# A change to a kernel

A Trainium2 kernel in raw Bass. Each change is traced through the code before it is run; then its result is given, and at the end why.

## The inputs

From the reference program:

~~~python
kernel_name = 'mk_vit_tower_d1_tok_img768_r4_1944f4'
~~~

The reference program's inputs, by name, type and shape:

~~~text
x: float32 [32, 3, 96, 96]
L0_tok_ln1_g: float32 [768]
L0_tok_ln1_b: float32 [768]
L0_tok_Wl: float32 [768, 192]
L0_tok_bl: float32 [192]
L0_tok_ln2_g: float32 [192]
L0_tok_ln2_b: float32 [192]
L0_attn_W_qkv: float32 [192, 576]
L0_attn_b_qkv: float32 [576]
L0_attn_W_out: float32 [192, 192]
L0_attn_b_out: float32 [192]
L0_ffn_w_router: float32 [192, 8]
L0_ffn_wi: float32 [8, 192, 768]
L0_ffn_wo: float32 [8, 768, 192]
~~~

## The kernel

This version passes the check below. Parts that the changes do not touch are left out, as marked.

~~~python
from contextlib import ExitStack
import concourse.bass as bass
from concourse import mybir
ALU = mybir.AluOpType
ACT = mybir.ActivationFunctionType
AX = mybir.AxisListType
F32 = mybir.dt.float32
F32R = mybir.dt.float32r
BF16 = mybir.dt.bfloat16
P = 128
B, C_IN, IMG = 32, 3, 96
PATCH = 16
SIDE = IMG // PATCH
T = SIDE * SIDE
N = B * T
NT = N // P
D_PATCH = PATCH * PATCH * C_IN
KJ = D_PATCH // P
D = 192
DH = D // 2
DT = D - P
HEADS, HD = 12, 16
H6 = DH // HD
HG = HEADS // H6
H3 = 3
G3 = HEADS // H3
PAIRS = B // 2
QROWS = 64 + T
NE = 8
GROUPS = 8
S = N // GROUPS
CAP = max(int(2 * 1.25 * S / NE), 4)
SLOTS = GROUPS * CAP
FF = 768
FM = FF // P
GP = GROUPS // 2
PS = 2 * CAP
PTOK = 2 * S
SHIFT = P - (2 * P - S)
ROWS = B // 2 * SIDE
QI = 8
NQ = B // QI
CHUNK = QI * T
QP = QI // 2
EPS = 1e-5
NEG = -1e30
LG = 256
LATE = NQ // 4 * 3 * QP - 1
assert all((LATE + i - 4 + 1) * 2 * T >= (i + 1) * P for i in range(NT))
assert SHIFT == S - P and NT == GROUPS + 1 and ROWS == DH
TABLES = 16 + NT
R_LSH, R_PICK2, R_SLOTBF = 2, 11, 21
def build(nc, x, ln1_g, ln1_b, Wl, bl, ln2_g, ln2_b, W_qkv, b_qkv, W_out, b_out, w_router, wi, wo, out, taps=None):
    v_dram = nc.dram_tensor("v_scratch", (N, D), F32, kind="Internal").ap()
    with ExitStack() as ctx:
        def sb(name, shape, dt=F32, where=ctx):
            return where.enter_context(nc.sbuf_tensor(name, shape, dt))
        def sem(name):
            return ctx.enter_context(nc.semaphore(name))
        bank = [ctx.enter_context(nc.psum_tensor(f"bank{i}", [P, 512], F32)) for i in range(8)]
# ... lines 61 to 65 left out
        minus_half = sb("minus_half", [P, NT])
# ... lines 67 to 71 left out
        moments = sb("moments", [P, NT, 2])
        rstd = sb("rstd", [P, NT])
        wr_sb = sb("wr_sb", [DH, 2, NE])
        wout_sb = sb("wout_sb", [DH, 2, D])
        bout_bc = sb("bout_bc", [P, D])
# ... lines 77 to 79 left out
        before = sb("before", [P, NT, P], BF16)
# ... lines 81 to 103 left out
            k_tmp = sb("k_tmp", [DH, 3, CHUNK], where=r2)
# ... lines 105 to 108 left out
            k_diag = sb("k_diag", [DH, 2, HG, H6, CHUNK], where=r2)
# ... lines 110 to 113 left out
            head_rows = sb("head_rows", [DH, H6], where=r2)
# ... lines 115 to 123 left out
                pmom = sb("pmom", [ROWS, 2, SIDE, 2], where=r4)
# ... lines 125 to 164 left out
        wl_in, aff_in, bias_in, wq_in, wo_in, bqk_in = sem("wl_in"), sem("aff_in"), sem("bias_in"), sem("wq_in"), sem("wo_in"), sem("bqk_in")
        wi_in = [sem(f"wi_in{i}") for i in range(2)]
        consts, vones, tables, scratch = sem("consts"), sem("vones"), sem("tables"), sem("scratch")
        bank_set = sem("bank_set")
        pstat_done, pmom_done, prstd_done, pshift_done, pnorm_act, pnorm_dve = (sem(s) for s in ("pstat_done", "pmom_done", "prstd_done", "pshift_done", "pnorm_act", "pnorm_dve"))
        pt_made, pt_act, pt_dve = sem("pt_made"), sem("pt_act"), sem("pt_dve")
        emb_made, emb_out = sem("emb_made"), sem("emb_out")
        st_done, mo_done, var_done, rstd_done = sem("st_done"), sem("mo_done"), sem("var_done"), sem("rstd_done")
        centred, norm_done, gain_done = sem("centred"), sem("norm_done"), sem("gain_done")
        aT_made, aT_done = sem("aT_made"), sem("aT_done")
        v_made, v_out, v_stored, v_loaded, v_ready = sem("v_made"), sem("v_out"), [sem(f"v_stored{i}") for i in range(3)], [sem(f"v_loaded{i}") for i in range(2)], sem("v_ready")
        masks = sem("masks")
        qk_made, q_out, k_out, k_ready = sem("qk_made"), sem("q_out"), sem("k_out"), sem("k_ready")
        sc_made, sm_masked, sm_max, sm_shift, p_done = sem("sc_made"), sem("sm_masked"), sem("sm_max"), sem("sm_shift"), sem("p_done")
        pT_made, pT_done, o_made, rs_done, o_done, oT_made, oT_done = (sem(s) for s in ("pT_made", "pT_done", "o_made", "rs_done", "o_done", "oT_made", "oT_done"))
        wout_made, res1 = sem("wout_made"), sem("res1")
        lg_made, route, ex_done, prio_made, slotT_made, slotT_done, ahi_done, alo_done = (sem(s) for s in ("lg_made", "route", "ex_done", "prio_made", "slotT_made", "slotT_done", "ahi_done", "alo_done"))
        d01_done, disp_made, ein_act, ein_dve, gate_made, gate_done = (sem(s) for s in ("d01_done", "disp_made", "ein_act", "ein_dve", "gate_made", "gate_done"))
        whi_done, wlo_done = sem("whi_done"), sem("wlo_done")
# ... lines 184 to 186 left out
        def y_bank(e, q, k):
            return bank[(6, 0, 2, 6)[q] + k if e == NE - 1 else 6 + k]
        LAST_BANKS = (4, 5, 0, 1)
        BATCHES = [range(0, 4), range(4, NT)]
        LN_SETS = [("emb", t, BATCHES[t]) for t in range(2)]
        ctx.enter_context(nc.allow_non_contiguous_dma("row-sized runs"))
        block = ctx.enter_context(nc.Block())
        def patch_unit(u):
            t, w, j = u // (2 * KJ), u // KJ % 2, u % KJ
            src = bank[u % 4][:, 0:3 * ROWS].rearrange("p (w r) -> p w r", w=3)
            dst = pT[:, j, t * ROWS * SIDE:(t + 1) * ROWS * SIDE].rearrange("p (r w) -> p w r", w=SIDE)[:, 3 * w:3 * w + 3, :]
            gain, bias = (v[:, j % 2, j // 2:j // 2 + 1] for v in (g1_sb, b1_sb))
            return src, dst, gain, bias
        @block.sync
        def _(sp):
            xv = x.rearrange("(t b) c (h q) w -> t c b h (q w)", t=2, q=PATCH)
            for t in range(2):
                for c in range(C_IN):
                    sp.dma_start(xin[:, t, c * PATCH:(c + 1) * PATCH, :, :], xv[t, c]).then_inc(x_in[t][c], 16)
                if t == 0:
                    sp.dma_start(wl_sb[:], Wl.rearrange("(f n c) e -> n f c e", f=2, c=C_IN)).then_inc(wl_in, 16)
            for dst, src in ((bl_bc, bl), (g2_bc, ln2_g), (b2_bc, ln2_b), (bv_bc, b_qkv[2 * D:3 * D])):
                sp.dma_start(dst[:], src.rearrange("(o n) -> o n", o=1).to_broadcast([P, D])).then_inc(bias_in, 16)
            for i in range(2):
                sp.dma_start(bqk_sb[:, i, :], b_qkv[i * D:(i + 1) * D].rearrange("(g p) -> p g", g=HG)).then_inc(bqk_in, 16)
            sp.dma_start(wqkv_sb[:], W_qkv.rearrange("(k p) n -> p k n", k=2)).then_inc(wq_in, 16)
            sp.dma_start(wout_sb[:], W_out.rearrange("(k p) n -> p k n", k=2)).then_inc(wo_in, 16)
            sp.dma_start(wr_sb[:], w_router.rearrange("(k p) n -> p k n", k=2)).then_inc(wo_in, 16)
            sp.dma_start(bout_bc[:], b_out.rearrange("(o n) -> o n", o=1).to_broadcast([P, D])).then_inc(wo_in, 16)
            def store_values(tiles):
                for i in tiles:
                    sp.wait_ge(v_out, i + 1)
                    sp.dma_start(v_dram[i * P:(i + 1) * P, :], v_sb[:, i % 3, :]).then_inc(v_stored[i % 3], 16)
            def load_values(q):
                for i in range(-(-q * CHUNK // P), -(-(q + 1) * CHUNK // P)):
                    sp.wait_ge(v_stored[i % 3], 16 * (i // 3 + 1))
                if q >= 1:
                    sp.wait_ge(v_ready, q)
                vq = v_dram[q * CHUNK:(q + 1) * CHUNK, :].rearrange("(b k) d -> k b d", k=T)
                for r in range(H3):
                    sp.dma_start(v_rep[r * T:(r + 1) * T, :, :], vq).then_inc(v_loaded[q % 2], 16)
            store_values(range(3))
            load_values(0)
            store_values(range(3, NT))
            for q in range(1, NQ):
                load_values(q)
            sp.wait_ge(tables, TABLES)
            for e in range(NE):
                if e >= 2:
                    sp.wait_ge(wlo_done, 2 * (e - 1))
                sp.dma_start(wi_raw[:, e % 2, 0, :], wi[e, 0:P, :]).then_inc(wi_in[e % 2], 16)
                for r in range(2):
                    sp.dma_start(wi_raw[r * DT:(r + 1) * DT, e % 2, 1, :], wi[e, P:D, :]).then_inc(wi_in[e % 2], 16)
                sp.dma_start(wo_raw[:, e % 2, :, :], wo[e].rearrange("(m p) d -> p m d", m=FM)).then_inc(wi_in[e % 2], 16)
            for i in range(NT):
                sp.wait_ge(fin_done, i + 1)
                sp.dma_start(out[i * P:(i + 1) * P, :], a[:, i, :]).then_inc(out_sent, 16)
            sp.wait_ge(out_sent, 16 * NT)
            if taps:
                for nm, ap in taps.items():
                    src = locals_[nm]
                    sp.dma_start(ap, src[:]).then_inc(out_sent, 16)
                sp.wait_ge(out_sent, 16 * (NT + len(taps)))
        locals_ = dict(h=h, a=a, aT=aT, qT=qT, oT=oT, gate=gate, slot=slot, slotT=slotT, y_acc=y_acc, pT=pT, k_diag=k_diag, v_diag=v_diag, ein_hi=ein_hi, probs=probs, sm=sm)
        @block.gpsimd
        def _(gp):
# ... lines 253 to 312 left out
            gp.iota(slot_no[:], pattern=[[64, 2], [1, CAP]], base=1, channel_multiplier=0, allow_small_or_imprecise_dtypes=True).then_inc(tables, 1)
            gp.iota(slot_of_row[:], pattern=[[0, 1]], base=1, channel_multiplier=1, allow_small_or_imprecise_dtypes=True).then_inc(tables, 1)
            gp.memset(second_row[:], 64.0 - CAP).then_inc(tables, 1)
            gp.wait_ge(tables, 9)
            gp.tensor_tensor(ones[:], row_ge[:], col_ge[:], ALU.subtract).then_inc(tables, 1)
            gp.affine_select(out=prev_tile[:], in_=prev_tile[:], compare_op=ALU.is_gt, fill=0.0, base=0,
                             pattern=[[SHIFT, NT], [-1, P]], channel_multiplier=0).then_inc(tables, 1)
            gp.affine_select(out=next_tile[:], in_=next_tile[:], compare_op=ALU.is_ge, fill=0.0, base=0,
                             pattern=[[-SHIFT, NT], [1, P]], channel_multiplier=0).then_inc(tables, 1)
            gp.tensor_copy(parity[:], row_ge[:, :, 0]).then_inc(tables, 1)
            gp.affine_select(out=second_row[:], in_=second_row[:], compare_op=ALU.is_ge, fill=0.0, base=-CAP,
                             pattern=[[0, 1]], channel_multiplier=1).then_inc(tables, 1)
            patch_rstd(1)
            gp.wait_ge(tables, 14)
            gp.tensor_tensor(col_ge[:], ones[:], ones[:], ALU.mult).then_inc(scratch, 1)
            gp.wait_ge(scratch, 2)
            gp.tensor_scalar(same[:], col_ge[:], -1.0, 1.0, ALU.mult, ALU.add).then_inc(scratch, 1)
            gp.wait_ge(scratch, 3)
            gp.affine_select(out=before[:], in_=same[:], compare_op=ALU.is_gt, fill=0.0, base=0,
                             pattern=[[0, NT], [1, P]], channel_multiplier=-1).then_inc(tables, 1)
            gp.tensor_tensor(slot_of_row[:], slot_of_row[:], second_row[:], ALU.add).then_inc(tables, 1)
            for t in range(NT):
                scale, off = (64.0, 0.0) if t % 2 else (-64.0, 64.0)
                gp.tensor_scalar(parity[:, t:t + 1], parity[:, t:t + 1], scale, off, ALU.mult, ALU.add).then_inc(tables, 1)
            for n in range(4):
                tiles = BATCHES[n // 2]
                lo, hi = tiles[0], tiles[-1] + 1
                gp.wait_ge(mo_done, [4, 8, 13, 18][n])
                gp.tensor_scalar(rstd[:, lo:hi], moments[:, lo:hi, 1], EPS, None, ALU.add).then_inc(var_done, 1)
                gp.wait_ge(var_done, n + 1)
                gp.tensor_tensor(rstd[:, lo:hi], rstd[:, lo:hi], minus_half[:, lo:hi], ALU.pow).then_inc(rstd_done, 1)
                if n == 1:
                    for b in range(2 * QI):
                        gp.tensor_copy(v_diag[:, b, :, :, HD], own_head[:, None, :].to_broadcast([H3 * T, G3, H3])).then_inc(vones, 1)
            for q in range(NQ):
                if q >= 2:
                    gp.wait_ge(sc_made, QP * (q - 1))
                for g in range(HG):
                    n = q * HG + g
                    gp.wait_ge(k_out, n + 1)
                    gp.tensor_tensor(k_diag[:, q % 2, g, :, :], k_tmp[:, n % 3, None, :].to_broadcast([DH, H6, CHUNK]),
                                     head_rows[:, :, None].to_broadcast([DH, H6, CHUNK]), ALU.mult).then_inc(k_ready, 1)
                if q >= 2:
                    gp.wait_ge(o_made, QP * (q - 1))
                gp.wait_ge(v_loaded[q % 2], 16 * H3 * (q // 2 + 1))
                for b in range(QI):
                    ins = gp.tensor_tensor(v_diag[:, q % 2 * QI + b, :, :, 0:HD],
                                           v_rep[:, b, :].rearrange("p (g h d) -> p g h d", g=G3, h=H3),
                                           own_head[:, None, :, None].to_broadcast([H3 * T, G3, H3, HD]), ALU.mult)
                ins.then_inc(v_ready, 1)
            def split_up(e):
                s = e % 2
                gp.wait_ge(whi_done, 2 * e + 1)
                gp.tensor_tensor(wi_lo[:, s, :, :], wi_raw[:, s, :, :], wi_hi[:, s, :, :].bitcast(F32), ALU.subtract).then_inc(wlo_done, 1)
            def split_down(e):
                s = e % 2
                gp.wait_ge(whi_done, 2 * e + 2)
                gp.tensor_tensor(wo_lo[:, s, :, :], wo_raw[:, s, :, 0:P], wo_hi[:, s, :, 0:P].bitcast(F32), ALU.subtract)
                gp.tensor_tensor(wo_hi[:, s, :, D:2 * P], wo_raw[:, s, :, P:D], wo_hi[:, s, :, P:D].bitcast(F32), ALU.subtract).then_inc(wlo_done, 1)
            for i in range(NT):
                gp.wait_ge(mo_done, 2 * NT + i + 1)
                gp.tensor_scalar(rstd[:, i:i + 1], moments[:, i, 1:2], EPS, None, ALU.add).then_inc(var_done, 1)
                gp.wait_ge(var_done, 4 + i + 1)
                gp.tensor_tensor(rstd[:, i:i + 1], rstd[:, i:i + 1], minus_half[:, i:i + 1], ALU.pow).then_inc(rstd_done, 1)
                if i == 1:
                    split_up(0)
                if i == 2:
                    split_down(0)
                if i == 4:
                    split_up(1)
# ... lines 383 to 392 left out
        def _(act):
            act.dma_start(g1_sb[:], ln1_g.rearrange("(f n c) -> n f c", f=2, c=C_IN)).then_inc(aff_in, 16)
            act.dma_start(b1_sb[:], ln1_b.rearrange("(f n c) -> n f c", f=2, c=C_IN)).then_inc(aff_in, 16)
            def patch_norm_act(t):
                act.wait_ge(pshift_done, 2 * t + 2)
                if t:
                    act.wait_ge(pt_made, 2 * KJ * t)
                for w in range(SIDE // 2, SIDE):
                    act.activation(xn[:, w, :].rearrange("p (r e) -> p r e", e=PATCH), xin[:, t, :, w, :], ACT.Identity,
                                   bias=pshift[:, t, w:w + 1], scale=prstd[:, t, w:w + 1]).then_inc(pnorm_act, 1)
            def patches_out(t, w):
                for u in range(KJ * (2 * t + w), KJ * (2 * t + w + 1), 2):
                    src, dst, gain, bias = patch_unit(u)
                    act.wait_ge(pt_made, u + 1)
                    act.activation(dst, src, ACT.Identity, bias=bias, scale=gain).then_inc(pt_act, 1)
            act.wait_ge(consts, 8)
            act.activation(act_warm[:], minus_half[:, 0:1], ACT.Identity)
            act.wait_ge(aff_in, 32)
            patch_norm_act(0)
            patches_out(0, 0)
            patches_out(0, 1)
            patch_norm_act(1)
            patches_out(1, 0)
            patches_out(1, 1)
            def transposed_out(i):
                act.wait_ge(aT_made, i + 1)
                act.activation(aT[:, :, i * P:(i + 1) * P], bank[6 + i % 2][0:DH, 0:2 * P].rearrange("p (k n) -> p k n", k=2),
                               ACT.Copy).then_inc(aT_done, 1)
            for i in BATCHES[0]:
                transposed_out(i)
            act.wait_ge(bqk_in, 32)
            def key_out(n):
                act.wait_ge(qk_made, 2 * n + 2)
                if n >= 3:
                    act.wait_ge(k_ready, n - 2)
                act.activation(k_tmp[:, n % 3, :], bank[7][0:DH, 0:CHUNK], ACT.Identity,
                               bias=bqk_sb[:, 1, n % HG:n % HG + 1]).then_inc(k_out, 1)
            def round_up_weights(e):
                s = e % 2
                act.wait_ge(wi_in[s], 16 * 4 * (e // 2 + 1))
                if e >= 2:
                    act.wait_ge(up_made, FM * (e - 1))
                act.activation(wi_hi[:, s, :, :], wi_raw[:, s, :, :], ACT.Copy).then_inc(whi_done, 1)
            def round_down_weights(e):
                s = e % 2
                if e >= 2:
                    act.wait_ge(down_made, e - 1)
                act.activation(wo_hi[:, s, :, 0:D], wo_raw[:, s, :, :], ACT.Copy).then_inc(whi_done, 1)
            def late_transposed(i):
                act.wait_ge(aT_made, NT + i + 1)
                act.activation(aT[:, :, i * P:(i + 1) * P], bank[7][0:DH, 0:2 * P].rearrange("p (k n) -> p k n", k=2), ACT.Copy).then_inc(aT_done, 1)
            for n in range(HG):
                key_out(n)
            for i in BATCHES[1]:
                transposed_out(i)
            for step in range(PAIRS + 4):
                p = step - 1
                if 0 <= p < PAIRS:
                    act.wait_ge(sm_shift, p + 1)
                    if p >= 2:
                        act.wait_ge(pT_made, p - 1)
                    act.activation(probs[:, p % 2, :, :], sm[:, p % 2, :, :], ACT.Exp, scale=HD ** -0.5).then_inc(p_done, 1)
                p = step - 2
                if 0 <= p < PAIRS:
# ... lines 457 to 459 left out
                    act.activation(probsT[:, p % 2, :, :], bank[2 + p % 2][0:H3 * T, 0:G3 * QROWS].rearrange("p (g q) -> p g q", g=G3),
                                   ACT.Copy).then_inc(pT_done, 1)
                p = step - 4
                if 0 <= p < PAIRS:
# ... lines 464 to 490 left out
            def eo_high(e):
                for r in range(2):
                    act.wait_ge(eo_made, 2 * e + r + 1)
                    if e >= 1:
                        act.wait_ge(y_made, 2 * GP * e)
                    if e == 0 and r == 0:
                        act.wait_ge(gate_done, 1)
                    for q in (2 * r, 2 * r + 1):
                        act.activation(eo_split[:, q, 0:D], bank[4 + r][0:PS, q % 2 * D:(q % 2 + 1) * D], ACT.Copy,
                                       scale=gate_slot[:, GP * e + q:GP * e + q + 1]).then_inc(eohi_done, 1)
            for e in range(NE):
# ... lines 502 to 515 left out
                for k in range(2):
                    act.activation(eoT[:, k, :], bank[2 + k][:, 0:SLOTS], ACT.Copy).then_inc(eoT_done, 1)
            eo_high(NE - 1)
        @block.tensor
        def _(pe):
            pe.wait_ge(consts, 12)
            pe.wait_ge(bank_set, 3)
            def embed(i):
                for j in range(KJ):
                    mm = pe.matmul(bank[(4 + i) % 8][:, 0:D], pT[:, j, i * P:(i + 1) * P], wl_sb[:, j % 2, j // 2, :],
                                   start=(j == 0), stop=(j == KJ - 1))
                mm.then_inc(emb_made, 1)
            for t in range(2):
                for v in range(2 * KJ):
                    u = 2 * KJ * t + v
                    j, w = v % KJ, v // KJ
                    if j == 0:
                        pe.wait_ge((pnorm_dve, pnorm_act)[w], SIDE // 2 * (t + 1))
                    if u >= 4:
                        pe.wait_ge(pt_act if u % 2 == 0 else pt_dve, (u - 4) // 2 + 1)
                    for k in range(3):
                        src = xn[:, 3 * w + k, j * P:(j + 1) * P]
                        mm = pe.transpose(bank[u % 4][:, k * ROWS:(k + 1) * ROWS], src, identity[0:ROWS, 0:ROWS])
                    mm.then_inc(pt_made, 1)
                pe.wait_ge(pt_act, KJ * (t + 1))
                pe.wait_ge(pt_dve, KJ * (t + 1))
                pe.wait_ge(wl_in, 16)
                for i in BATCHES[t]:
                    if i >= 8:
                        pe.wait_ge(emb_out, i - 7)
                    embed(i)
            def transpose_norm(i):
                pe.wait_ge(norm_done, [*range(4 + 1, 8 + 1), *range(13 + 1, 18 + 1)][i])
                if i >= 2:
                    pe.wait_ge(aT_done, i - 1)
                if i == 4:
                    pe.wait_ge(q_out, HG)
                    pe.wait_ge(k_out, HG)
                for k in range(2):
                    mm = pe.transpose(bank[6 + i % 2][0:DH, k * P:(k + 1) * P], a[:, i, k * DH:(k + 1) * DH], identity[:])
                mm.then_inc(aT_made, 1)
            def values(i):
                pe.wait_ge(aT_done, i + 1)
                if i == 0:
                    pe.wait_ge(wq_in, 16)
                if i >= 2:
                    pe.wait_ge(v_out, i - 1)
                for k in range(2):
                    mm = pe.matmul(bank[4 + i % 2][:, 0:D], aT[:, k, i * P:(i + 1) * P], wqkv_sb[:, k, 2 * D:3 * D], start=(k == 0), stop=(k == 1))
                mm.then_inc(v_made, 1)
            def project(n):
                q, g = n // HG, n % HG
                for i in range(2):
                    if n == 0:
                        pe.wait_ge(aT_done, len(BATCHES[0]))
                    else:
                        pe.wait_ge(k_out if i else q_out, n)
                    if n == HG:
                        pe.wait_ge(aT_done, NT)
# ... lines 575 to 583 left out
            def late_project(i):
                if i == 0:
                    pe.wait_ge(wo_in, 48)
                    pe.wait_ge(q_out, HG * NQ)
                    pe.wait_ge(k_out, HG * NQ)
                pe.wait_ge(oT_done, min(PAIRS, -(-(i + 1) * P // (2 * T))))
                if i:
                    pe.wait_ge(res1, i)
                for k in range(2):
                    mm = pe.matmul(bank[6][:, 0:D], oT[0:DH, k, i * P:(i + 1) * P], wout_sb[:, k, :], start=(k == 0), stop=(k == 1))
                mm.then_inc(wout_made, 1)
            def late_transpose(i):
                pe.wait_ge(norm_done, 2 * NT + i + 1)
                if i:
                    pe.wait_ge(aT_done, NT + i)
                for k in range(2):
                    mm = pe.transpose(bank[7][0:DH, k * P:(k + 1) * P], a[:, i, k * DH:(k + 1) * DH], identity[:])
                mm.then_inc(aT_made, 1)
            def logits(i):
                pe.wait_ge(aT_done, NT + i + 1)
                for k in range(2):
                    mm = pe.matmul(bank[7][:, LG + i * NE:LG + (i + 1) * NE], aT[:, k, i * P:(i + 1) * P], wr_sb[:, k, :], start=(k == 0), stop=(k == 1))
                mm.then_inc(lg_made, 1)
# ... lines 607 to 612 left out
            for step in range(PAIRS + 4):
                p = step
                if p < PAIRS:
                    if p % QP == 0:
                        pe.wait_ge(q_out, HG * (p // QP + 1))
                        pe.wait_ge(k_ready, HG * (p // QP + 1))
                    if p >= 2:
                        pe.wait_ge(sm_masked, p - 1)
                    for b in range(2):
                        tok = (2 * p + b) % QI * T
                        s = p // QP % 2
                        for g in range(HG):
                            mm = pe.matmul(bank[p % 2][64 * b:64 * b + T, g * H6 * T:(g + 1) * H6 * T], qT[:, s, g, tok:tok + T],
                                           k_diag[:, s, g, :, tok:tok + T], start=True, stop=True)
                    mm.then_inc(sc_made, 1)
                if step % QP < HG and step // QP + 1 < NQ:
                    project((step // QP + 1) * HG + step % QP)
# ... lines 630 to 639 left out
                if 0 <= p < PAIRS:
                    pe.wait_ge(pT_done, p + 1)
                    if p % QP == 0:
                        pe.wait_ge(v_ready, p // QP + 1)
                    if p == 0:
                        pe.wait_ge(v_out, NT)
                        pe.wait_ge(vones, 2 * QI)
                    if p >= 1:
                        pe.wait_ge(o_done, p)
# ... lines 649 to 708 left out
            def gates_to_slots(q):
                for e in range(NE):
                    n = 2 * (GP * e + q)
                    mm = pe.matmul(bank[6][0:PS, n:n + 2], gate_rows[:, e, q * PS:(q + 1) * PS], sum_halves[:, e, :], start=True, stop=True)
                mm.then_inc(gate_made, 1)
            def transpose_out(e):
                pe.wait_ge(eoT_done, 2 * e + 2)
                for r in range(2):
                    pe.wait_ge(comb_done, GP * (e + 1))
                    for gg in range(2):
                        rows = slice((2 * r + gg) * PS, (2 * r + gg + 1) * PS)
                        pe.transpose(bank[4 + r][0:PS, gg * D:gg * D + P], eoT[:, 0, rows], identity[:])
                        mm = pe.matmul(bank[4 + r][0:PS, gg * D + P:(gg + 1) * D], eoT[:, 1, rows], fold[:], start=True, stop=True)
                    mm.then_inc(eo_made, 1)
            def slots_bc(e, q):
                n = GP * e + q
                if e == 0 and q == 0:
                    pe.wait_ge(slotT_done, 2)
                if q >= 2:
                    pe.wait_ge(comb_done, n - 1)
                elif e >= 1:
                    pe.wait_ge(eolo_done, GP * e)
                    pe.wait_ge(eohi_done, GP * e)
                pe.matmul(bank[4 + q % 2][0:PS, 0:PTOK], pick[:, e, :], slotT[:, q * PTOK:(q + 1) * PTOK], start=True, stop=True).then_inc(bc_made, 1)
# ... lines 733 to 781 left out
                    def tail_columns():
                        return pe.matmul(bank[3][:, 0:SLOTS], wo_hi[:, s, m, P:2 * P], hid_hi[:, m, :], start=(m == 0), stop=(m == FM - 1))
# ... lines 784 to 796 left out
            def back_to_tokens(i):
                pe.wait_ge(y_done, 2 * GP * (NE - 1) + 2 * -(-(i + 1) * P // PTOK))
                if i >= 4:
                    pe.wait_ge(fin_done, i - 3)
                elif i < 2:
                    pe.wait_ge(eolo_done, GP * NE)
                b = LAST_BANKS[i % 4]
                pe.transpose(bank[b][:, 0:P], y_acc[:, 0, i * P:(i + 1) * P], identity[:])
                mm = pe.matmul(bank[b][:, P:D], y_acc[:, 1, i * P:(i + 1) * P], fold[:], start=True, stop=True)
                mm.then_inc(yt_made, 1)
# ... lines 807 to 814 left out
        def _(dve):
            def normalize(i, src, dst, n):
                dve.tensor_scalar(dst, src, moments[:, i, 0:1], rstd[:, i:i + 1], ALU.subtract, ALU.mult).then_inc(norm_done, 1)
            def statistics(tiles, n0):
                for n, i in enumerate(tiles):
                    dve.bn_stats(stats[:, i, :], h[:, i, :]).then_inc(st_done, 1)
                for n, i in enumerate(tiles):
                    dve.wait_ge(st_done, n0 + n + 1)
                    dve.bn_aggr(moments[:, i, :], stats[:, i, :]).then_inc(mo_done, 1)
            def channel_stats(t, c, ws):
                for w in ws:
                    if w == ws[0]:
                        dve.wait_ge(x_in[t][c], 16)
                    dve.bn_stats(pstats[:, t, w, c, :], xin[:, t, c * PATCH:(c + 1) * PATCH, w, :]).then_inc(pstat_done, 1)
            def patch_moments(t, ws):
                for w in ws:
                    dve.wait_ge(pstat_done, SIDE * (C_IN * t + 2) + w + 1)
                    dve.bn_aggr(pmom[:, t, w, :], pstats[:, t, w, :, :]).then_inc(pmom_done, 1)
            def patch_norm(t):
                dve.wait_ge(prstd_done, 4 * t + 2)
                if t:
                    dve.wait_ge(pt_made, KJ * (2 * t - 1))
                dve.wait_ge(pmom_done, SIDE * t + SIDE // 2)
                for w in range(SIDE // 2):
                    dve.tensor_scalar(xn[:, w, :].rearrange("p (r e) -> p r e", e=PATCH), xin[:, t, :, w, :], pmom[:, t, w, 0:1], prstd[:, t, w:w + 1], ALU.subtract, ALU.mult).then_inc(pnorm_dve, 1)
            def add_bias(i):
                dve.wait_ge(emb_made, i + 1)
                dve.tensor_tensor(h[:, i, :], bank[(4 + i) % 8][:, 0:D], bl_bc[:], ALU.add).then_inc(emb_out, 1)
            def embedded(t, between):
# ... lines 844 to 858 left out
                for n in range(w):
                    between(2, n)
                dve.wait_ge(rstd_done, 2 * t + 2)
                for n, i in enumerate(tiles):
                    normalize(i, h[:, i, :], a[:, i, :], 0)
                    between(3, n)
            def value_out(i):
                dve.wait_ge(v_made, i + 1)
                if i >= 3:
                    dve.wait_ge(v_stored[i % 3], 16 * (i // 3))
                dve.tensor_tensor(v_sb[:, i % 3, :], bank[4 + i % 2][:, 0:D], bv_bc[:], ALU.add).then_inc(v_out, 1)
            def query_out(n):
                q, g = n // HG, n % HG
                if n == 0:
                    dve.wait_ge(bqk_in, 32)
                dve.wait_ge(qk_made, 2 * n + 1)
                if q >= 2:
                    dve.wait_ge(sc_made, QP * (q - 1))
                dve.tensor_scalar(qT[:, q % 2, g, :], bank[6][0:DH, 0:CHUNK], bqk_sb[:, 0, g:g + 1], None, ALU.add).then_inc(q_out, 1)
            def patch_out(u):
                src, dst, gain, bias = patch_unit(u)
                dve.wait_ge(pt_made, u + 1)
                dve.tensor_scalar(dst, src, gain, bias, ALU.mult, ALU.add).then_inc(pt_dve, 1)
            for i in (0, 1, 4):
                dve.memset(bank[i][:], 1.0).then_inc(bank_set, 1)
            left, right = range(0, SIDE // 2), range(SIDE // 2, SIDE)
            for c in range(C_IN):
                for ws in (left, right):
                    channel_stats(0, c, ws)
                    if c == C_IN - 1:
                        patch_moments(0, ws)
            patch_norm(0)
            dve.wait_ge(aff_in, 32)
            for n, u in enumerate(range(1, 2 * KJ, 2)):
                patch_out(u)
                channel_stats(1, n // 2, (left, right)[n % 2])
                if n // 2 == C_IN - 1:
                    patch_moments(1, (left, right)[n % 2])
            patch_norm(1)
            for u in range(2 * KJ + 1, 4 * KJ, 2):
                patch_out(u)
            dve.wait_ge(bias_in, 64)
            for i in BATCHES[0]:
                add_bias(i)
            embedded(0, lambda stage, n: add_bias(4 + n) if stage == 2 else None)
            add_bias(NT - 1)
            def first_values_and_queries(stage, n):
                todo = {(0, 2): (value_out, 0), (0, 4): (value_out, 1), (1, 2): (value_out, 2), (1, 4): (value_out, 3),
                        (2, 0): (query_out, 0), (3, 1): (query_out, 1)}
                if (stage, n) in todo:
                    f, k = todo[stage, n]
                    f(k)
            embedded(1, first_values_and_queries)
            for i in BATCHES[1]:
                value_out(i)
            def late_residual(i):
                dve.wait_ge(wout_made, i + 1)
                dve.wait_ge(gain_done, i + 1)
                dve.tensor_tensor(h[:, i, :], bank[6][:, 0:D], h[:, i, :], ALU.add).then_inc(res1, 1)
                dve.wait_ge(res1, i + 1)
                statistics([i], 2 * NT + i)
            def late_normalize(i):
                dve.wait_ge(rstd_done, 4 + i + 1)
                normalize(i, h[:, i, :], a[:, i, :], 0)
            dve.wait_ge(masks, 8)
            for step in range(PAIRS + 4):
                p = step
                if p < PAIRS:
                    s = p % 2
                    dve.wait_ge(sc_made, p + 1)
                    if p >= 2:
                        dve.wait_ge(p_done, p - 1)
                    dve.tensor_tensor(sm[:, s, :, :], bank[s][0:QROWS, 0:HEADS * T].rearrange("p (h k) -> p h k", h=HEADS),
                                      causal[:, None, :].to_broadcast([QROWS, HEADS, T]), ALU.add).then_inc(sm_masked, 1)
                    dve.wait_ge(sm_masked, p + 1)
                    dve.tensor_reduce(smax[:, s, :], sm[:, s, :, :], AX.X, ALU.max).then_inc(sm_max, 1)
                    dve.wait_ge(sm_max, p + 1)
                    dve.tensor_tensor(sm[:, s, :, :], sm[:, s, :, :], smax[:, s, :, None].to_broadcast([QROWS, HEADS, T]), ALU.subtract).then_inc(sm_shift, 1)
                if step % QP < HG and step // QP + 1 < NQ:
                    query_out((step // QP + 1) * HG + step % QP)
                p = step - 3
                if 0 <= p < PAIRS:
# ... lines 941 to 944 left out
                    dve.wait_ge(rs_done, p + 1)
                    if p >= 2:
                        dve.wait_ge(oT_made, p - 1)
                    dve.tensor_tensor(o_sb[:, s, :, :], o[:, :, 0:HD], rsum[:, s, :, None].to_broadcast([QROWS, HEADS, HD]), ALU.mult).then_inc(o_done, 1)
                if step >= LATE + 1:
                    late_normalize(step - LATE - 1)
                if step == LATE - 1:
                    dve.wait_ge(wo_in, 48)
                if 0 <= step - LATE + 1 < NT:
                    i = step - LATE + 1
                    dve.tensor_tensor(h[:, i, :], h[:, i, :], bout_bc[:], ALU.add).then_inc(gain_done, 1)
                if step >= LATE:
                    late_residual(step - LATE)
            late_normalize(NT - 1)
            count = [0]
            def link(ins):
                count[0] += 1
                ins.then_inc(route, 1)
                dve.wait_ge(route, count[0])
            def bc(ap):
                return ap[:, :, None].to_broadcast([P, NT, NE])
            exp_bc = expert_no[:, None, :].to_broadcast([P, NT, NE])
            dve.wait_ge(lg_made, NT)
            dve.wait_ge(tables, TABLES)
            logit = bank[7][:, LG:LG + NT * NE].rearrange("p (t e) -> p t e", t=NT)
            link(dve.tensor_reduce(top[:, 0, :], logit, AX.X, ALU.max))
# ... lines 971 to 995 left out
            def ein_last(g):
                dve.wait_ge(disp_made, 4 * g + 3)
                dve.tensor_copy(ein_tail[:, :, g * CAP:(g + 1) * CAP],
                                bank[4 * (g % 2) + 2][:, 0:NE * CAP].rearrange("p (e c) -> p e c", e=NE)).then_inc(ein_dve, 1)
# ... lines 1000 to 1013 left out
            def eo_low(e):
                for r in range(2):
                    dve.wait_ge(eohi_done, GP * e + 2 * r + 2)
                    for q in (2 * r, 2 * r + 1):
                        for src, dst in (((P, D), (D, 2 * P)), ((0, P), (2 * P, 3 * P))):
                            ins = dve.scalar_tensor_tensor(eo_split[:, q, dst[0]:dst[1]], bank[4 + r][0:PS, q % 2 * D + src[0]:q % 2 * D + src[1]],
                                                           gate_slot[:, GP * e + q:GP * e + q + 1], eo_split[:, q, src[0]:src[1]].bitcast(F32),
                                                           ALU.mult, ALU.subtract)
                        ins.then_inc(eolo_done, 1)
            def add_y(e, q):
                for k in range(2):
                    n = 2 * (GP * e + q) + k
                    dve.wait_ge(y_made, n + 1)
                    dst = y_acc[:, k, q * PTOK:(q + 1) * PTOK]
                    if e == 0:
                        dve.tensor_copy(dst, bank[6 + k][:, 0:PTOK]).then_inc(y_done, 1)
                    else:
                        dve.wait_ge(y_done, n + 1 - 2 * GP)
                        dve.tensor_tensor(dst, y_bank(e, q, k)[:, 0:PTOK], dst, ALU.add).then_inc(y_done, 1)
            def slot_rows(e, q):
                n = GP * e + q
                dve.wait_ge(bc_made, n + 1)
                if e >= 2:
                    dve.wait_ge(y_made, 2 * GP * (e - 2) + 2 * q + 2)
                dve.tensor_scalar(comb[:, e % 2, q, :], bank[4 + q % 2][0:PS, 0:PTOK], slot_of_row[:], None, ALU.is_equal).then_inc(comb_done, 1)
# ... lines 1039 to 1054 left out
            def finish(i):
                dve.wait_ge(yt_made, i + 1)
                dve.tensor_tensor(a[:, i, :], bank[LAST_BANKS[i % 4]][:, 0:D], h[:, i, :], ALU.add).then_inc(fin_done, 1)
# ... lines 1058 to 1067 left out
_NAMES = ["x", "L0_tok_ln1_g", "L0_tok_ln1_b", "L0_tok_Wl", "L0_tok_bl", "L0_tok_ln2_g", "L0_tok_ln2_b",
          "L0_attn_W_qkv", "L0_attn_b_qkv", "L0_attn_W_out", "L0_attn_b_out", "L0_ffn_w_router", "L0_ffn_wi", "L0_ffn_wo"]
def kernel(**inputs):
# ... lines 1071 to 1075 left out
    for name in _NAMES:
        arrays[name] = np.ascontiguousarray(inputs[name])
        args.append(nc.dram_tensor(name, arrays[name].shape, F32, kind="ExternalInput").ap())
    out = nc.dram_tensor("out", (N, D), F32, kind="ExternalOutput").ap()
# ... lines 1080 to 1083 left out
~~~

## The check

Each version is built for the chip and then run in the instruction-level simulator with its race detector on. The run must end, and the outputs must be finite and agree with the reference within bounds. A version can fail by a data race, a semaphore race, a deadlock, NaN or inf, wrong values, a read of memory that it has not written, or a refusal by the build. The simulator fills memory that was never written with NaN and refuses most reads of bytes that still belong to an earlier tile. The race detector takes semaphore waits and drains, with what follows from them, as order. Queue order serves between TensorE's matmuls and transposes, except in the row-tile case below; on another engine it does not order a compute instruction's write after an earlier compute instruction's read, whatever the distance. It also counts as data races, when nothing orders them, two engines on one PSUM bank and 32-partition quadrant, reads included; two matmuls from different row tiles of one tiling mode into one bank and quadrant; and two Pool instructions in which different Q7 cores both read or both write the same 16 partitions, the cores being counted from each operand's start partition. A wait on an engine's compute instruction covers its earlier compute instructions. Most reads of SBUF or PSUM bytes last written under another tensor's name are refused, padding included.

## Change 1, to the kernel above

~~~diff
--- before.py
+++ after.py
@@ -44,6 +44,7 @@
 QP = QI // 2
 EPS = 1e-5
 NEG = -1e30
+STATS_BETWEEN = 2
 LG = 256
 LATE = NQ // 4 * 3 * QP - 1
 assert all((LATE + i - 4 + 1) * 2 * T >= (i + 1) * P for i in range(NT))
@@ -197,6 +198,14 @@
             dst = pT[:, j, t * ROWS * SIDE:(t + 1) * ROWS * SIDE].rearrange("p (r w) -> p w r", w=SIDE)[:, 3 * w:3 * w + 3, :]
             gain, bias = (v[:, j % 2, j // 2:j // 2 + 1] for v in (g1_sb, b1_sb))
             return src, dst, gain, bias
+        UNITS = range(4 * KJ)
+        dve_units = [u for u in UNITS if u % 2 or u == 0]
+        act_units = [u for u in UNITS if u not in dve_units]
+        def wait_unit_out(pe, u):
+            if u in dve_units:
+                pe.wait_ge(pt_dve, dve_units.index(u) + 1)
+            else:
+                pe.wait_ge(pt_act, act_units.index(u) + 1)
         @block.sync
         def _(sp):
             xv = x.rearrange("(t b) c (h q) w -> t c b h (q w)", t=2, q=PATCH)
@@ -400,8 +409,8 @@
                 for w in range(SIDE // 2, SIDE):
                     act.activation(xn[:, w, :].rearrange("p (r e) -> p r e", e=PATCH), xin[:, t, :, w, :], ACT.Identity,
                                    bias=pshift[:, t, w:w + 1], scale=prstd[:, t, w:w + 1]).then_inc(pnorm_act, 1)
-            def patches_out(t, w):
-                for u in range(KJ * (2 * t + w), KJ * (2 * t + w + 1), 2):
+            def patches_out(t):
+                for u in [u for u in act_units if u // (2 * KJ) == t]:
                     src, dst, gain, bias = patch_unit(u)
                     act.wait_ge(pt_made, u + 1)
                     act.activation(dst, src, ACT.Identity, bias=bias, scale=gain).then_inc(pt_act, 1)
@@ -409,11 +418,9 @@
             act.activation(act_warm[:], minus_half[:, 0:1], ACT.Identity)
             act.wait_ge(aff_in, 32)
             patch_norm_act(0)
-            patches_out(0, 0)
-            patches_out(0, 1)
+            patches_out(0)
             patch_norm_act(1)
-            patches_out(1, 0)
-            patches_out(1, 1)
+            patches_out(1)
             def transposed_out(i):
                 act.wait_ge(aT_made, i + 1)
                 act.activation(aT[:, :, i * P:(i + 1) * P], bank[6 + i % 2][0:DH, 0:2 * P].rearrange("p (k n) -> p k n", k=2),
@@ -532,13 +539,13 @@
                     if j == 0:
                         pe.wait_ge((pnorm_dve, pnorm_act)[w], SIDE // 2 * (t + 1))
                     if u >= 4:
-                        pe.wait_ge(pt_act if u % 2 == 0 else pt_dve, (u - 4) // 2 + 1)
+                        wait_unit_out(pe, u - 4)
                     for k in range(3):
                         src = xn[:, 3 * w + k, j * P:(j + 1) * P]
                         mm = pe.transpose(bank[u % 4][:, k * ROWS:(k + 1) * ROWS], src, identity[0:ROWS, 0:ROWS])
                     mm.then_inc(pt_made, 1)
-                pe.wait_ge(pt_act, KJ * (t + 1))
-                pe.wait_ge(pt_dve, KJ * (t + 1))
+                for u in (2 * KJ * (t + 1) - 2, 2 * KJ * (t + 1) - 1):
+                    wait_unit_out(pe, u)
                 pe.wait_ge(wl_in, 16)
                 for i in BATCHES[t]:
                     if i >= 8:
@@ -889,13 +896,17 @@
                         patch_moments(0, ws)
             patch_norm(0)
             dve.wait_ge(aff_in, 32)
-            for n, u in enumerate(range(1, 2 * KJ, 2)):
+            todo = [(c, w) for c in range(C_IN) for w in range(SIDE)]
+            for u in [u for u in dve_units if u < 2 * KJ]:
                 patch_out(u)
-                channel_stats(1, n // 2, (left, right)[n % 2])
-                if n // 2 == C_IN - 1:
-                    patch_moments(1, (left, right)[n % 2])
+                for c, w in [todo.pop(0) for _ in range(STATS_BETWEEN)]:
+                    channel_stats(1, c, [w])
+            for c, w in todo:
+                channel_stats(1, c, [w])
+                if c == C_IN - 1:
+                    patch_moments(1, [w])
             patch_norm(1)
-            for u in range(2 * KJ + 1, 4 * KJ, 2):
+            for u in [u for u in dve_units if u >= 2 * KJ]:
                 patch_out(u)
             dve.wait_ge(bias_in, 64)
             for i in BATCHES[0]:
~~~

### Trace

**1. The diff, hunk by hunk.**
- A constant `STATS_BETWEEN = 2`.
- `dve_units`, `act_units` and `wait_unit_out` set out which engine evacuates which patch unit (`pt_dve`, `pt_act`, PSUM banks 0 to 3, `pT`).
- ACT: `patches_out(t)` walks `act_units` of one t instead of even u.
- PE: the reuse wait before unit u and the two waits before embedding use `wait_unit_out`.
- DVE: `patch_out` walks `dve_units`. The `channel_stats(1, ...)` calls come from a list `todo`, two per unit, and the remainder follows with `patch_moments(1, [w])`. This touches `pstats`, `pmom`, `pstat_done`, `pmom_done`.

**2. The unit lists.** `D_PATCH` is 16·16·3 = 768, so `KJ` = 6 and there are 24 units. `dve_units` = 0, 1, 3, 5, ..., 23, which is 13 units. `act_units` = 2, 4, ..., 22, which is 11. Every unit is in exactly one list. The names are function locals defined before the engine blocks, and `pe` is passed in. ACT takes 2, 4, 6, 8, 10 for t=0 and 12, ..., 22 for t=1. DVE takes 0, 1, 3, 5, 7, 9, 11, then 13, ..., 23.

**3. Can PE overwrite a bank before it is read?** Unit 4 waits for unit 0: `dve_units.index(0) + 1` = 1 on `pt_dve`. Unit 5 waits for unit 1: `pt_dve` 2. Unit 6 waits for unit 2: `pt_act` 1. Unit 7 waits for unit 3: `pt_dve` 3. In the middle, unit 14 waits for unit 10: `act_units.index(10) + 1` = 5. The last, unit 23, waits for unit 19, index 10, so `pt_dve` 11. Each engine increments in list order, so each value means the named unit. Closed by `wait_unit_out(pe, u - 4)`.

**4. Is all of `pT` written before embedding?** For t=0 PE waits units 10 and 11: `pt_act` 5 and `pt_dve` 7, the full t=0 counts. For t=1, units 22 and 23 give `pt_act` 11 and `pt_dve` 13, the totals. Each of these covers the earlier instructions of its engine. No gap here.

**5. Unit 0 on DVE.** `patch_out(0)` is a `tensor_scalar` from PSUM bank 0 with two `[P, 1]` SBUF scalars, the form already used for odd units. It waits `pt_made` 1. PE produces unit 0 after `pnorm_dve` 3, which `patch_norm(0)` has given earlier on DVE, so no cycle. `aff_in` 32 is waited before it. Legal and ordered.

**6. The statistics list by hand.** `todo` has 3·6 = 18 pairs, c outermost: (0,0) to (0,5), (1,0) to (1,5), (2,0) to (2,5). The first DVE loop has 7 units: u = 0 pops (0,0), (0,1); u = 1 pops (0,2), (0,3); u = 3 pops (0,4), (0,5); u = 5 pops (1,0), (1,1); u = 7 pops (1,2), (1,3); u = 9 pops (1,4), (1,5); u = 11 pops (2,0), (2,1). That is 14 pairs. For the popped pairs, this loop calls only `channel_stats(1, c, [w])`.

The remainder is (2,2), (2,3), (2,4), (2,5). For each, `c == C_IN - 1` holds and `patch_moments(1, [w])` runs, for w = 2, 3, 4, 5.

**7. Is `pmom[:, 1, 0]` or `pmom[:, 1, 1]` written anywhere?** The printed writer of `pmom` is `dve.bn_aggr(pmom[:, t, w, :], ...)` in `patch_moments`. For t=1 the old code called it with `left` at n = 4 and `right` at n = 5, all six w. The new code calls it only in the remainder loop. The pairs (2,0) and (2,1) were popped between units, where no `patch_moments` call stands. So w = 0 and w = 1 of t = 1 never get moments. The suspicion does not close.

**8. The count on `pmom_done`.** t=0 gives 6 increments and t=1 gives 4, a final value of 10 instead of 12. `pstat_done` itself is sound: (2,w) for t=1 is increment 18 + 12 + w + 1 = 31 + w, which equals `SIDE * (C_IN * 1 + 2) + w + 1`.

`patch_norm(1)` waits `pmom_done` 6 + 3 = 9. The value 10 meets it, though the increments are those of w = 2, 3, 4 and 5. So this wait no longer stands for the left three columns, and does not stop the reader.

**9. The readers.** `patch_norm(1)` reads `pmom[:, t, w, 0:1]` for w = 0, 1, 2 as a pointer scalar. With w = 0 and 1 these bytes have had no write. Before that it waits `prstd_done` 6, given by GpSimd in `patch_rstd(1)`, which is left out. That function must form `prstd` for the left columns, which `patch_norm` uses as `prstd[:, t, w:w + 1]`; its exact waits are not shown. The wait of `4 * t + 2` out of four per t fits two halves, the left first. With a left-half wait at 9, it proceeds and takes the unwritten variances of w = 0 and 1.

`pmom` is taken in the scope `where=r4`, and the patch phase is the earliest work printed, so nothing printed has filled these bytes before.

**10. Could a hang come first?** If the left-out code waits for all six columns of t=1, the threshold is 12 and 10 is the most reached. Then `pshift_done` 4 is not given and ACT stops in `patch_norm_act(1)`. If it waits by halves, the left half passes at 9 and reads unwritten memory before the right half stalls. A hang is therefore the main rival, and turns on an unseen line.

**11. Remaining places.** `channel_stats` with a single w repeats `wait_ge(x_in[t][c], 16)`, which is harmless. The second DVE loop takes 13, ..., 23 as before. The later name `todo` in `first_values_and_queries` is local to that function. The read-after-write concern of the Trainium skill's VectorE page, that the DRAIN after every DVE op does not make a same-engine read-after-write safe, is met for `pstats` by the `pstat_done` wait; for `pmom` with w = 0 and 1 there is no write to wait for.

**12. Weighing.** The redistribution of units is consistent. The certain fault is that two of the six moments for t = 1 are missing. Its expected first showing is a read of never-written `pmom` bytes, let through by the wait of 9 against a count of 10. A stall at 12 ranks second, because it depends on the omitted `patch_rstd`, and a NaN reported downstream ranks third. The forecast is a failure by a read of memory never written.

Verdict before the run: it reads memory that it has not written, or goes out of bounds (chance of passing: 3 in 100).

### Result

The version read memory that it had not written, or went out of bounds.

~~~text
RuntimeError: Attempt to read data for sbuf tensor pmom (id: 63) accessed memory that's partially uninitialized
~~~

## Trying a fix

Steps 6 to 9 already found it: `pmom`, the tensor named in the message (id 63), lacks the t = 1 moments of columns 0 and 1. The repair must aggregate each last-channel pair where the first loop pops it; no other printed loop has the slip.

~~~diff
--- before.py
+++ after.py
@@ -902,4 +902,6 @@
                 for c, w in [todo.pop(0) for _ in range(STATS_BETWEEN)]:
                     channel_stats(1, c, [w])
+                    if c == C_IN - 1:
+                        patch_moments(1, [w])
             for c, w in todo:
                 channel_stats(1, c, [w])
~~~

After unit 11, pairs (2,0) and (2,1) now get moments behind `pstat_done` 31 and 32. The remainder adds columns 2 to 5, so `pmom_done` ends at 12, and 9 again means the left three columns. The new unit split keeps each bank wait matched to its evacuation. The remaining risk is a left-out wait on the old totals of 12 for `pt_act` or `pt_dve`: `pt_act` now ends at 11. A pass is likely. Chance of passing: 90 in 100.

The patched version passed the check.

The run confirms that the message is gone, and by the code all six t = 1 moments are issued before `patch_norm(1)`; the patched version was not run on a chip. The repair need not aggregate a pair where the first loop pops it: by the code, one `patch_moments(1, range(SIDE))` after the remainder loop, in place of its call there, would also write all six columns in order before `patch_norm(1)` (not run). The patch cures the fault and gives up no part of the change: two pairs per unit remain. The feared left-out wait for 12 on `pt_act` did not stop the run. A `STATS_BETWEEN` of 3 would still fail while the kernel is built: seven units would ask for 21 of 18 pairs, and the seventh would call `todo.pop(0)` on an empty list.

## Why change 1 failed

The check refuses a read of memory that the version has not written, and a counting wait shows only how many increments came, not which columns. Before the change, `patch_moments(1, ...)` followed each `channel_stats` of the last channel in the same loop, first for `left`, then for `right`, so nine increments meant the left three.

The read that raised the error is likely in the left-out `patch_rstd(1)`; the message does not name the instruction.

A chip would be harmed (not run): by the code, two columns of the second half would be normalised with a mean from whatever SBUF held.

The trace in hindsight. Steps 6 and 7 decided it, and their counts hold, as do the 13 and 11 units of step 2 and the 31 + w of step 8. Step 9's account of the waits in `patch_rstd`, and step 10's rival of a stall at 12, rested on left-out lines. The result settles that an uninitialised read of `pmom` came before any stall; it does not settle whether a later wait would have hung. Step 12's NaN stayed behind the refusal of the read. In the patched version the count reaches 12, so neither the stall nor the missing moments remain, and the run showed no second fault.

To carry over. When a loop that both produced partial statistics and closed them is split into an interleaved part and a remainder, list which items each part takes and check that the closing call is made for every item. A counting wait below the total can pass with the wrong items done.
